# A change to a kernel

A Trainium2 kernel in Tile. Each change is traced through the code before it is run; then its result is given, and at the end why.

## The inputs

From the reference program:

~~~python
kernel_name = 'mk_adaln_attn_ffn_d2_seqx_r4_903e4a'
~~~

The reference program's inputs, by name, type and shape:

~~~text
x: float32 [8, 512, 256]
cond_1024: float32 [8, 256]
L0_cond_weight: float32 [1, 256, 256, 1]
L0_attn_adj_rows: int32 [32768]
L0_attn_adj_cols: int32 [32768]
L0_attn_adj_vals: float32 [32768]
L0_attn_wq: float32 [256, 64]
L0_attn_wk: float32 [256, 64]
L0_attn_wv_w: float32 [256, 256]
L0_attn_wv_b: float32 [256]
L0_attn_qkv_w: float32 [256, 1536]
L0_attn_out_w: float32 [512, 256]
L0_attn_out_b: float32 [256]
L0_attn_conv_w: float32 [8, 1, 33, 1]
L0_cond2_Wx: float32 [256, 1024]
L0_cond2_Wh: float32 [256, 1024]
L0_cond2_b: float32 [1024]
L0_ffn_Wq: float32 [256, 1024]
L0_ffn_bq: float32 [1024]
L0_ffn_Wk: float32 [256, 1024]
L0_ffn_bk: float32 [1024]
L0_ffn_Wv: float32 [256, 1024]
L0_ffn_bv: float32 [1024]
L0_ffn_Wr: float32 [256, 16]
L0_ffn_br: float32 [16]
L0_ffn_Wo: float32 [256, 256]
L0_ffn_bo: float32 [256]
L1_cond_base_up: float32 [256, 256]
L1_cond_base_down: float32 [256, 256]
L1_cond_ln_gamma: float32 [256]
L1_cond_ln_beta: float32 [256]
L1_cond_W1: float32 [256, 256]
L1_cond_bias1: float32 [256]
L1_cond_W2: float32 [256, 8192]
L1_cond_bias2: float32 [8192]
L1_attn_norm_weight: float32 [256]
L1_attn_w_qkv: float32 [3072, 256]
L1_attn_w_out: float32 [256, 1024]
L1_attn_persist_mem: float32 [16, 4, 64]
L1_cond2_Wx: float32 [256, 256]
L1_cond2_Wh: float32 [256, 256]
L1_cond2_b: float32 [256]
L1_ffn_gate_w: float32 [256, 16]
L1_ffn_gate_b: float32 [16]
L1_ffn_shared_wg: float32 [256, 128]
L1_ffn_shared_wu: float32 [256, 128]
L1_ffn_shared_wd: float32 [128, 256]
L1_ffn_experts_wg: float32 [16, 256, 128]
L1_ffn_experts_wu: float32 [16, 256, 128]
L1_ffn_experts_wd: float32 [16, 128, 256]
~~~

## The kernel

This version passes the check below. Parts that the changes do not touch are left out, as marked.

~~~python
from contextlib import ExitStack
import numpy as np
import concourse.bass as bass
import concourse.tile as tile
from concourse import mybir
from concourse.masks import make_causal_mask, make_identity
F32 = mybir.dt.float32
I32 = mybir.dt.int32
U32 = mybir.dt.uint32
AF = mybir.ActivationFunctionType
ALU = mybir.AluOpType
AX = mybir.AxisListType
PSUM = bass.MemoryType.PSUM
DRAM = bass.MemoryType.DRAM
P = 128
B = 8
S = 512
D = 256
# ... lines 19 to 25 stand in the diff
        nc = self.nc
        c = es.enter_context(tc.tile_pool(name="const", bufs=1))
        self.ident = c.tile([P, P], F32, name="ident")
        make_identity(nc, self.ident)
        self.ones = c.tile([P, P], F32, name="ones")
        nc.vector.memset(self.ones, 1.0)
        self.cols = c.tile([P, 10], F32, name="cols")
        nc.sync.dma_start(out=self.cols, in_=inp["cols"])
        self.cond = c.tile([B, D], F32, name="cond")
        nc.sync.dma_start(out=self.cond, in_=inp["cond"])
        self.condT = c.tile([P, 2, B], F32, name="condT")
        condp = c.tile([B, D], F32, name="condp")
        nc.sync.dma_start(out=condp, in_=inp["cond_p"])
        self.h0T = c.tile([P, 2, B], F32, name="h0T")
        self.xT = c.tile([P, 2, B, S], F32, name="xT")
        with tc.tile_pool(name="c_ps", bufs=1, space=PSUM) as ps:
            pt = ps.tile([P, 2, B], F32, name="pt")
            for k in range(2):
                nc.tensor.transpose(pt[:, k, :], self.cond[:, k * P : (k + 1) * P], self.ident[:B, :B])
            nc.vector.tensor_copy(self.condT, pt)
            ph = ps.tile([P, 2, B], F32, name="ph")
            for k in range(2):
                nc.tensor.transpose(ph[:, k, :], condp[:, k * P : (k + 1) * P], self.ident[:B, :B])
            nc.vector.tensor_copy(self.h0T, ph)
    def pool(self, es, name, bufs=1, space=None):
        if space is None:
            return es.enter_context(self.tc.tile_pool(name=name, bufs=bufs))
        return es.enter_context(self.tc.tile_pool(name=name, bufs=bufs, space=space))
def bcast_rows(ap, parts, dims, offset=0):
    return bass.AP(ap.tensor, ap.offset + offset, [[0, parts]] + [list(d) for d in dims])
# ... lines 56 to 59 left out
def nystrom(K, dr, denseT, xgT):
    nc, inp = K.nc, K.inp
    ident, ones = K.ident, K.ones
    mm = nc.tensor.matmul
    H, PR, M = 8, 4, 64
    with ExitStack() as es:
        npool = K.pool(es, "n")
        big = K.pool(es, "n_big", 7)
        sp = K.pool(es, "n_s", 2)
# ... lines 69 to 83 left out
        for hh in range(2):
            r = slice(hh * 64, hh * 64 + 64)
            for pr in range(PR):
                nc.gpsimd.tensor_copy(eyes[r, pr, :], ident[r, r])
# ... lines 88 to 97 left out
        for b in range(B):
            nc.vector.tensor_reduce(
                pooled.rearrange("p c (b m) -> p c b m", b=B)[:, :, b, :],
                denseT[:, :, b, :].rearrange("p c (m l) -> p c m l", l=8),
                AX.X,
                ALU.add,
            )
        qlT = big.tile([P, PR, S], F32, name="qlT", tag="big")
        klT = big.tile([P, PR, S], F32, name="klT", tag="big")
# ... lines 107 to 112 left out
        a2 = big.tile([P, PR, B, M], F32, name="a2", tag="big")
# ... lines 114 to 116 left out
        for pr in range(PR):
# ... lines 118 to 122 left out
            nc.vector.tensor_reduce(st2[:, pr, :], p2, AX.X, ALU.max)
            nc.vector.tensor_tensor(a2[:, pr], p2, st2[:, pr, :].unsqueeze(2).to_broadcast([P, B, M]), ALU.subtract)
            nc.scalar.activation(a2[:, pr], a2[:, pr], AF.Exp)
            nc.vector.tensor_reduce(s2[:, pr], a2[:, pr], AX.X, ALU.add)
            nc.vector.reciprocal(s2[:, pr], s2[:, pr])
            nc.vector.tensor_tensor(a2[:, pr], a2[:, pr], s2[:, pr].unsqueeze(2).to_broadcast([P, B, M]), ALU.mult)
            nc.vector.tensor_reduce(s2[:, pr], a2[:, pr], AX.X, ALU.add)
            pc = pq.tile([2, S], F32, name="pc", tag="pq")
            mm(pc, halves, a2[:, pr].rearrange("p b m -> p (b m)"), start=True, stop=True)
            nc.vector.tensor_reduce(cm[:, pr : pr + 1], pc, AX.X, ALU.max)
        nc.vector.tensor_reduce(mx[:, 0:1], s2.rearrange("p r b -> p (r b)"), AX.X, ALU.max)
        nc.vector.tensor_reduce(mx[0:2, 1:2], cm, AX.X, ALU.max)
        pm = pq.tile([1, 2, P], F32, name="pm", tag="pq")
        for i in range(2):
            nc.tensor.transpose(pm[:, i, :], mx[:, i : i + 1], ident)
        m12 = npool.tile([1, 2], F32, name="m12")
        nc.vector.tensor_reduce(m12, pm, AX.X, ALU.max)
# ... lines 140 to 153 left out
        X = npool.tile([P, PR, M], F32, name="X")
        nc.vector.tensor_copy(X, a2[:, :, 0, :])
        pX = pairs(X, eyes, "pX")
        XT = npool.tile([P, PR, M], F32, name="XT")
        nc.scalar.copy(XT, pX)
        Z = zp.tile([P, PR, M], F32, name="Z", tag="Z")
        ZT = zp.tile([P, PR, M], F32, name="ZT", tag="ZT")
        nc.vector.tensor_scalar(Z, XT, rs, None, ALU.mult)
        nc.vector.tensor_scalar(ZT, X, rs, None, ALU.mult)
        for it in range(6):
            py = pairs(XT, Z, "py")
            pyt = pairs(Z, XT, "pyt")
            T = zp.tile([P, PR, M], F32, name="T", tag="T")
            YT = zp.tile([P, PR, M], F32, name="YT", tag="YT")
            nc.vector.scalar_tensor_tensor(T, py, -1.0, eye[:, 0], ALU.mult, ALU.add)
            nc.scalar.copy(YT, pyt)
            for n in (1, 2):
                px = pairs(YT, T, "px")
                T = zp.tile([P, PR, M], F32, name="T", tag="T")
# ... lines 173 to 175 left out
            Z = zp.tile([P, PR, M], F32, name="Z", tag="Z")
# ... lines 177 to 179 left out
        qT = big.tile([P, PR, S], F32, name="qT", tag="big")
        kT = big.tile([P, PR, S], F32, name="kT", tag="big")
# ... lines 182 to 187 left out
        v = big.tile([P, 4, S], F32, name="v", tag="big")
# ... lines 189 to 194 left out
        for pr in range(PR):
# ... lines 196 to 202 left out
            nc.vector.tensor_reduce(nm, p3, AX.X, ALU.max, negate=True)
            nc.scalar.activation(e3, p3, AF.Exp, bias=nm, accum_out=sm)
            nc.vector.reciprocal(sm, sm)
            pt3 = pt_.tile([P, 4, P], F32, name="pt3", tag="pt")
            for c in range(4):
                nc.tensor.transpose(pt3[:, c, :], e3[:, c * P : (c + 1) * P], ident)
# ... lines 209 to 216 left out
        a1T = big.tile([P, PR, S], F32, name="a1T", tag="big")
        for c in range(4):
            a1 = sp.tile([P, PR, 2, M], F32, name="a1")
            mx1 = sp.tile([P, 2, PR], F32, name="mx1")
            for hh in range(2):
# ... lines 222 to 225 left out
                nc.vector.tensor_reduce(mx1[:, hh, :], p1, AX.X, ALU.max)
                nc.vector.tensor_tensor(a1[:, :, hh, :], p1, mx1[:, hh, :].unsqueeze(2).to_broadcast([P, PR, M]), ALU.subtract)
# ... lines 228 to 230 left out
            nc.vector.tensor_reduce(sm1, a1f, AX.X, ALU.add)
            nc.vector.reciprocal(sm1, sm1)
            nc.gpsimd.tensor_tensor(a1f, a1f, sm1.unsqueeze(2).to_broadcast([P, H, M]), ALU.mult)
            pt1 = pt_.tile([P, PR, P], F32, name="pt1", tag="pt")
            for pr in range(PR):
                nc.tensor.transpose(pt1[:, pr, :], a1[:, pr].rearrange("p h m -> p (h m)"), ident)
# ... lines 237 to 240 left out
        oT = big.tile([P, PR, S], F32, name="oT", tag="big")
        for pr in range(PR):
            po = pp.tile([P, S], F32, name="po", tag="po")
            for hh in range(2):
                r = slice(hh * 64, hh * 64 + 64)
                h = 2 * pr + hh
                for j in range(4):
                    lo, hi = max(0, j * P - 16), min(S, j * P + 144)
                    at = lo - (j * P - 16)
                    mm(po[r, lo:hi], v[:, j, h * 64 : h * 64 + 64], toep[:, h, at : at + hi - lo], start=(j == 0), stop=False, skip_group_check=True)
                mm(po[r, :], W2[r, pr, :], a1T[r, pr, :], start=False, stop=True, skip_group_check=True)
            nc.scalar.copy(oT[:, pr, :], po)
        for dc in range(2):
            pg = ps.tile([P, S], F32, name="pg", tag="mm")
            for pr in range(PR):
                mm(pg, outw[:, pr, dc * P : (dc + 1) * P], oT[:, pr, :], start=(pr == 0), stop=(pr == PR - 1))
            nc.vector.tensor_scalar(xgT[:, dc, :], pg, K.cols[:, dc : dc + 1], None, ALU.add)
def modulated(K, denseT):
    nc, inp = K.nc, K.inp
    ident, xT = K.ident, K.xT
    mm = nc.tensor.matmul
    with ExitStack() as es:
        tp = K.pool(es, "a_wt")
        ep = K.pool(es, "a_e", 8)
        sp = K.pool(es, "a_w", 3)
# ... lines 266 to 269 left out
        for b in range(B):
# ... lines 271 to 274 left out
            et.append(t)
# ... lines 276 to 290 left out
        nc.vector.tensor_copy(sel, ident[0:B, 0:B].unsqueeze(2).to_broadcast([B, B, P]))
        for b in range(B):
# ... lines 293 to 297 left out
            for dc in range(2):
                pd = ps.tile([P, 2, D], F32, name="pd", tag="mm")
                for lh in range(2):
                    at = lh * 256 + dc * P
                    for k in range(2):
                        mm(pd[:, lh, :], et[b][:, k, at : at + P], wn[:, k, :], start=(k == 0), stop=(k == 1))
                (nc.scalar.copy if dc else nc.vector.tensor_copy)(denseT[:, dc, b, :].rearrange("p (o lh) -> p lh o", lh=2), pd)
        for b in range(B):
            for dc in range(2):
                pt = ps.tile([P, 2, 2, P], F32, name="pt", tag="mm")
                for k in range(2):
                    for lh in range(2):
                        at = lh * 256 + dc * P
                        nc.tensor.transpose(pt[:, k, lh, :], et[b][:, k, at : at + P], ident)
                nc.scalar.copy(xT[:, dc, b, :].rearrange("p (k i lh) -> p k lh i", k=2, lh=2), pt)
def edge_sums(K, enc0, ps, pq, dr, alpha):
    nc, inp = K.nc, K.inp
    mm = nc.tensor.matmul
    NE = E // P
    with ExitStack() as es:
        xp = K.pool(es, "x")
        sp = K.pool(es, "x_s", 3)
        rows = xp.tile([P, NE], I32, name="rows")
# ... lines 321 to 363 left out
        for c in range(NE):
            nc.gpsimd.indirect_dma_start(
                out=gath[:, c : c + 1],
                out_offset=None,
                in_=sdr[:, :],
                in_offset=bass.IndirectOffsetOnAxis(ap=idx[:, c : c + 1], axis=0),
# ... lines 370 to 372 left out
        GR = 16
        for g in range(NE // GR):
# ... lines 375 to 382 left out
            for c in range(GR):
                at = g * GR + c
# ... lines 385 to 395 left out
        nc.vector.tensor_reduce(nmA, pr, AX.X, ALU.max, negate=True)
# ... lines 397 to 402 left out
    mm = nc.tensor.matmul
# ... lines 404 to 460 left out
    for _ in range(5):
# ... lines 462 to 477 left out
def lstm(K, hT, rest, weights, extra):
    nc, inp = K.nc, K.inp
    ident, xT = K.ident, K.xT
    mm = nc.tensor.matmul
    STT = nc.vector.scalar_tensor_tensor
    XB = GT
    RB = 8
    with ExitStack() as es:
        wp = K.pool(es, "l_w")
        sp = K.pool(es, "l_s", 3)
        rp = K.pool(es, "l_r", 2)
        xp = K.pool(es, "l_xw", 2)
# ... lines 490 to 499 left out
        X = sp.tile([P, 4, 2, B], F32, name="X", tag="X")
        nc.vector.memset(X[:, 3], 0.0)
        def project(t0):
            xw = xp.tile([P, 1024], F32, name="xw", tag="xw")
            px = psx.tile([P, 1024], F32, name="px", tag="px")
            xc = xp.tile([P, 2, P], F32, name="xc", tag="xc")
# ... lines 506 to 524 left out
        for _ in proj:
# ... lines 526 to 528 left out
        ring = None
        seed(0, xw)
        E = mybir.EngineType
        es.enter_context(K.tc.manual_schedule(engines={E.PE, E.Activation, E.DVE}))
        for t in range(S):
            if t % RB == 0:
                last = ring
                ring = rp.tile([P, RB, 2, B], F32, name="ring", tag="ring")
# ... lines 537 to 546 left out
            G = sp.tile([P, 4, 2, 32], F32, name="G", tag="G")
# ... lines 548 to 554 left out
            X = sp.tile([P, 4, 2, B], F32, name="X", tag="X")
# ... lines 556 to 571 left out
        for _ in extra:
            pass
def routed_heads(K, hT, T):
    nc, inp = K.nc, K.inp
    ident, ones, xT = K.ident, K.ones, K.xT
    mm = nc.tensor.matmul
    NH, NA = 16, 4
    with ExitStack() as es:
# ... lines 580 to 584 left out
        sp = K.pool(es, "f_s", 4)
# ... lines 586 to 601 left out
        nc.vector.tensor_reduce(nm, lg, AX.X, ALU.max, negate=True)
# ... lines 603 to 605 left out
        top = wp.tile([B, 8], F32, name="top")
        topi = wp.tile([B, 8], U32, name="topi")
        nc.vector.max(out=top, in_=lg)
        nc.vector.max_index(out=topi, in_max=top, in_values=lg)
# ... lines 610 to 650 left out
        W, Q, V, SM, ET, OT = {}, {}, {}, {}, {}, {}
        def gather(b):
            w = gp.tile([P, 2, NA, 192], F32, name="w", tag="w")
            bs = gp.tile([P, 4, 3], F32, name="bs", tag="bs")
            for k in range(2):
                for s in range(NA):
                    nc.gpsimd.indirect_dma_start(
                        out=w[:, k, s, :],
                        out_offset=None,
                        in_=inp["moh_w"],
                        in_offset=bass.IndirectOffsetOnAxis(ap=wof[:, b, k, s : s + 1], axis=0),
                    )
            for i in range(4):
                nc.gpsimd.indirect_dma_start(
                    out=bs[:, i, :],
                    out_offset=None,
                    in_=inp["moh_b"],
                    in_offset=bass.IndirectOffsetOnAxis(ap=bof[:, b, i : i + 1], axis=0),
# ... lines 669 to 695 left out
        def values(b):
            w = W[b][0]
            v = V[b] = qp.tile([P, 4, NA, 64], F32, name="v", tag="v")
            for cc in range(2):
                pv = pj.tile([P, 2, NA, 64], F32, name="pv", tag="pj")
                for c in range(2):
                    at = (2 * cc + c) * P
# ... lines 703 to 722 left out
        def transposes(b, c):
            sm = SM.pop((b, c))
            ET[b, c] = []
            for a in range(NA):
                pt = ptr.tile([P, 4, P], F32, name="pt", tag="pt")
# ... lines 728 to 746 left out
                px = pj.tile([P, S], F32, name="px", tag="pj")
# ... lines 748 to 784 left out
        self.down = load_kp(nc, wp, inp["base_down"], "down", D)
# ... lines 786 to 805 left out
def adaptive_hidden(K, hT):
    nc, inp = K.nc, K.inp
    mm = nc.tensor.matmul
    with ExitStack() as es:
# ... lines 810 to 821 left out
        nc.vector.tensor_reduce(st[:, 0:1], K.cond, AX.X, ALU.add)
# ... lines 823 to 831 left out
        pt = ps.tile([P, 2, B], F32, name="pt", tag="ps")
        for k in range(2):
            nc.tensor.transpose(pt[:, k, :], xm[:, k * P : (k + 1) * P], K.ident[:B, :B])
        nc.vector.tensor_copy(cT, pt)
# ... lines 836 to 842 left out
    mm = nc.tensor.matmul
    with ExitStack() as es:
        sp = K.pool(es, "d_s", 2)
# ... lines 846 to 860 left out
class Attention:
    def __init__(self, K, T, es):
        self.K, self.T, nc = K, T, K.nc
# ... lines 864 to 869 left out
        self.rp = K.pool(es, "t_r", 3)
# ... lines 871 to 873 left out
        self.sp = K.pool(es, "t_s", 4)
# ... lines 875 to 879 left out
    def bank(self, shape, name):
        return self.pmm.tile(shape, F32, name=name, tag="mm")
    def adapt(self, b):
        K, T, nc, mm = self.K, self.T, self.K.nc, self.K.nc.tensor.matmul
# ... lines 884 to 887 left out
        for dst, base, lhs, rhs in ((Wd, T.down, 2, 3), (Wu, T.up, 1, 0)):
# ... lines 889 to 899 left out
    def residual(self, b):
        K, nc, mm = self.K, self.K.nc, self.K.nc.tensor.matmul
        y = self.yp.tile([P, 2, S], F32, name="y")
        for m in range(2):
            py = self.bank([P, S], "py")
            for k in range(2):
                mm(py, self.Wu[:, k, m * P : (m + 1) * P], self.mid[:, k, :], start=(k == 0), stop=(k == 1))
            nc.vector.tensor_tensor(y[:, m, :], py, K.xT[:, m, b, :], ALU.add)
        self.y = y
    def norm(self, b):
        K, nc, mm, y = self.K, self.K.nc, self.K.nc.tensor.matmul, self.y
# ... lines 911 to 921 left out
    def rotated(self, b, g, i):
        K, T, nc, mm = self.K, self.T, self.K.nc, self.K.nc.tensor.matmul
# ... lines 924 to 928 left out
        A, R = [], []
        for h in range(2):
# ... lines 931 to 933 left out
            a = self.rp.tile([P, S], F32, name="ra", tag="ra")
            r = self.rp.tile([P, S], F32, name="rr", tag="rr")
            nc.vector.tensor_tensor(a, pp, T.cos, ALU.mult)
            nc.vector.tensor_tensor(r, pp, T.sin, ALU.mult)
            A.append(a)
            R.append(r)
        nc.gpsimd.tensor_tensor(t[:, 0, off : off + S], A[0], R[1], ALU.subtract)
        nc.gpsimd.tensor_tensor(t[:, 1, off : off + S], A[1], R[0], ALU.add)
    def values(self, b, g):
        T, nc, mm = self.T, self.K.nc, self.K.nc.tensor.matmul
        v = self.v[b, g] = self.vp.tile([P, 4, D], F32, name="v", tag="v")
        for cc in range(2):
            pv = self.bank([P, 2, D], "pv")
            for i in range(2):
                at = (2 * cc + i) * P
                for k in range(2):
                    mm(pv[:, i, :], self.hn[b][:, k, at : at + P], T.wqkv[:, k, 2048 + g * D : 2048 + (g + 1) * D], start=(k == 0), stop=(k == 1))
            nc.scalar.copy(v[:, 2 * cc : 2 * cc + 2, :], pv)
    def scores(self, b, g, c):
        T, nc, mm = self.T, self.K.nc, self.K.nc.tensor.matmul
# ... lines 954 to 956 left out
        at = slice(c * P, n)
        lo = 4 if c == 3 else 0
        pe = [self.psc.tile([P, S], F32, name="pe", tag="pe") for _ in range(4)]
        for h in range(2):
            for a in range(4):
                r = slice(32 * a, 32 * a + 32)
                mm(pe[a][:, 0 : w - lo], q[r, h, at], k[r, h, lo:w], start=(h == 0), stop=(h == 1))
        sm = [self.mp.tile([P, 4 + S], F32, name="sm", tag="sm") for _ in range(4)]
        nm = self.sp.tile([P, 4], F32, name="nm", tag="nm")
        su = self.sp.tile([P, 4], F32, name="su", tag="su")
        if lo:
            pp = self.bank([P, 4, 4], "ppm")
            for h in range(2):
                mm(pp.rearrange("p a m -> p (a m)"), q[:, h, at], T.pmkd[:, g, h], start=(h == 0), stop=(h == 1))
            first = self.sp.tile([P, 4], F32, name="first", tag="first")
            for a in range(4):
                nc.vector.tensor_scalar(sm[a][:, 0:4], pp[:, a, :], -1.0 / 8.0, None, ALU.mult)
            nc.vector.tensor_reduce(first, pp, AX.X, ALU.max)
            nc.vector.tensor_scalar(first, first, -1.0 / 8.0, None, ALU.mult)
        for a in range(4):
            nc.vector.tensor_tensor_reduce(
                out=sm[a][:, lo:w], in0=pe[a][:, 0 : w - lo], in1=T.mask[:, S - n + lo : 4 + S], scale=-1.0 / 8.0,
                scalar=first[:, a : a + 1] if lo else 3.0e38, op0=ALU.add, op1=ALU.min, accum_out=nm[:, a : a + 1],
# ... lines 980 to 986 left out
        if g == 0:
            self.pme[b, c] = self.sp.tile([P, 16, 4], F32, name="pme", tag=f"pme{c}", bufs=2)
# ... lines 989 to 991 left out
    def transposes(self, b, g, c):
        K, nc = self.K, self.K.nc
        sm = self.sm.pop((b, g, c))
        eT = self.eT[b, g, c] = []
        for a in range(4):
            pt = self.ptr.tile([P, 4, P], F32, name="pt", tag="pt")
            for j in range(c + 1):
                nc.tensor.transpose(pt[:, j, :], sm[a][:, 4 + j * P : 4 + (j + 1) * P], K.ident)
            t = self.ep.tile([P, 4, P], F32, name="eT", tag="eT")
            (nc.scalar.copy if a == 3 else nc.vector.tensor_copy)(t[:, 0 : c + 1, :], pt[:, 0 : c + 1, :])
            eT.append(t)
    def average(self, b, g, c):
        nc, mm = self.K.nc, self.K.nc.tensor.matmul
        eT, v = self.eT.pop((b, g, c)), self.v[b, g]
# ... lines 1006 to 1014 left out
    def output(self, b, dc):
        K, T, nc, mm = self.K, self.T, self.K.nc, self.K.nc.tensor.matmul
        if dc == 0:
            pt = self.bank([64, 4, P], "ptm")
            for c in range(4):
                nc.tensor.transpose(pt[:, c, :], self.pme.pop((b, c)).rearrange("p h m -> p (h m)"), K.ident)
            self.eM = self.yp.tile([64, S], F32, name="eM")
            nc.vector.tensor_copy(self.eM, pt.rearrange("p c q -> p (c q)"))
        o = slice(dc * P, dc * P + P)
        px = self.bank([P, S], "px")
# ... lines 1025 to 1029 left out
def l1_attention(K, T):
    with ExitStack() as es:
        A = Attention(K, T, es)
        A.adapt(0)
        A.residual(0)
        A.norm(0)
        for i in (1, 0):
            A.rotated(0, 0, i)
        A.values(0, 0)
        units = [(b, g, c) for b in range(B) for g in range(4) for c in range(4)]
        for n in range(len(units) + 2):
            if n < len(units):
                b, g, c = units[n]
                A.scores(b, g, c)
                nb, ng = (b, g + 1) if g < 3 else (b + 1, 0)
                if nb < B:
                    if c == 0:
                        A.rotated(nb, ng, 1)
                    elif c == 1:
                        A.rotated(nb, ng, 0)
                    elif c == 2:
                        A.values(nb, ng)
                if c == 3 and g < 3 and b + 1 < B:
                    (A.adapt, A.residual, A.norm)[g](b + 1)
            if 0 < n <= len(units):
                A.transposes(*units[n - 1])
            if n > 1:
                A.average(*units[n - 2])
                b, g, c = units[n - 2]
                if b and g == 0 and c < 2:
                    A.output(b - 1, c)
        for dc in range(2):
            A.output(B - 1, dc)
# ... lines 1063 to 1078 stand in the diff
            if k == 1:
                M.later(lambda n=n, px=px: K.nc.vector.tensor_tensor(M.xw[:, n, :], px, M.rbias, ALU.add))
            yield 1
def rnn_seed(K, M, t):
    pick = K.ident.rearrange("p (b t) -> p t b", b=B)
    for j in range(4):
        K.nc.tensor.matmul(
            M.pg[t % 2][32 * j : 32 * j + B], pick[:, t % XB, :], M.xw[:, t // XB, 64 * j : 64 * j + 64], start=True, stop=False
        )
def rnn_step(K, M, t):
    nc, mm = K.nc, K.nc.tensor.matmul
    at = t % XB
    if at == 0:
        M.last, M.ring = M.ring, M.rg.tile([P, XB, 2, 32], F32, name="ring", tag="ring")
    pg = M.pg[t % 2]
    for k in range(2):
        hp = K.h0T[:, k, :] if t == 0 else (M.ring[:, at - 1, k, 0:B] if at else M.last[:, XB - 1, k, 0:B])
        for j in range(4):
            mm(pg[32 * j : 32 * j + B], hp, M.wh[:, k, 64 * j : 64 * j + 64], start=False, stop=(k == 1))
    if t + 1 < S:
# ... lines 1099 to 1118 stand in the diff
        xc = chunk_x(K, M, t0 // XB, "xc")
        hk = [hT[:, k].rearrange("p b t -> p (b t)") for k in range(2)]
        yield 0
        yield 0
        po = M.pd.tile([P, D + NE], F32, name="po", tag="pd")
# ... lines 1124 to 1139 stand in the diff
        mm(pw[:, 0], M.wg[:, 1, :], hk[1], start=False, stop=True)
        for k in range(2):
            mm(pw[:, 1], M.wu[:, k, :], hk[k], start=(k == 0), stop=(k == 1))
# ... lines 1143 to 1150 stand in the diff
        later(lambda: nc.vector.tensor_tensor(a, pw[:, 1], a, ALU.mult))
        yield 0
        yield 0
        pd = M.pd.tile([P, D], F32, name="pd", tag="pd")
        mm(pd, a, M.wd, start=True, stop=False)
        yield 1
# ... lines 1157 to 1163 stand in the diff
                acc.rearrange("p (j k r) -> p j k r", j=4, k=2),
                pd.rearrange("p (j k r) -> p j k r", j=4, k=2),
                hr.rearrange("p (k j r) -> p j k r", j=4, k=2),
                ALU.add,
            )
# ... lines 1169 to 1176 stand in the diff
        for i in range(2):
            nc.vector.tensor_tensor(
                oh[i], M.iota.unsqueeze(1).to_broadcast([P, C, NE]), ti[:, :, i : i + 1].to_broadcast([P, C, NE]), ALU.is_equal
            )
        yield 0
        both = rp("both", [C, NE])
        nc.vector.tensor_tensor(both, oh[0], oh[1], ALU.add)
        run, half = rp("run", [C + 1, NE]), rp("half", [C + 1, NE])
        nc.vector.memset(run[:, 0, :], 0.0)
# ... lines 1186 to 1192 stand in the diff
            if d == 2:
                yield 0
        run = src
        yield 0
        pk = M.psx.tile([P, C + 1, NE], F32, name="pk", tag="px")
        mm(pk[:, 0:C, :].rearrange("p c e -> p (c e)"), M.before, both.rearrange("p c e -> p (c e)"), start=True, stop=False)
        mm(pk[:, 0:C, :].rearrange("p c e -> p (c e)"), K.ones, run[:, 0:C, :].rearrange("p c e -> p (c e)"), start=False, stop=True)
        mm(pk[:, C, :], K.ones, run[:, C, :], start=True, stop=True)
        yield 0
        ni, nt, end, base = rp("ni", [NE], I32), rp("nt", [NE]), rp("end", [NE]), rp("base", [NE])
        nc.vector.tensor_scalar(ni, pk[:, C, :], 127.0, None, ALU.add)
        nc.vector.tensor_scalar(ni, ni, 7, None, ALU.arith_shift_right)
        nc.vector.tensor_copy(nt, ni)
        yield 0
        nc.vector.tensor_tensor_scan(end, K.ones[:, 0:NE], nt, 0.0, ALU.mult, ALU.add)
        nc.vector.tensor_tensor(base, end, nt, ALU.subtract)
        nc.vector.tensor_scalar(base, base, float(P), None, ALU.mult)
        yield 0
        rk = rp("rk", [C, NE])
        nc.vector.tensor_tensor(rk, pk[:, 0:C, :], base.unsqueeze(1).to_broadcast([P, C, NE]), ALU.add)
        self.row, rf = rp("row", [C, 2], I32), rp("rf", [C, 2])
        for i in range(2):
            nc.vector.tensor_tensor(oh[i], oh[i], rk, ALU.mult)
            nc.vector.tensor_reduce(rf[:, :, i], oh[i], AX.X, ALU.add)
# ... lines 1217 to 1236 stand in the diff
        yield 0
        nc.vector.tensor_scalar(ex, ex, float(NE - 1), float(P), ALU.min, ALU.mult)
        self.wrow = rp("wrow", [NT], I32)
        nc.vector.tensor_scalar(self.wrow, ex, M.pcol, None, ALU.add)
        rs = rp("rs", [C])
        self.tw = rp("tw", [C, 2])
        nc.vector.tensor_tensor(rs, top[:, :, 0], top[:, :, 1], ALU.add)
        yield 0
# ... lines 1245 to 1259 stand in the diff
            if k == 0:
                T[m] = M.pxt.tile([P, 2, P], F32, name="pt", tag="xt"), M.sp.tile([P, 2, P], F32, name="xT", tag="xT")
            pt, xT = T[m]
            nc.tensor.transpose(pt[:, k, :], X[m][:, k * P : (k + 1) * P], K.ident)
            later(lambda: nc.scalar.copy(xT[:, k, :], pt[:, k, :]))
# ... lines 1265 to 1290 stand in the diff
                nc.sync.dma_start(out=self.ys[m * P : (m + 1) * P, :], in_=y)
# ... lines 1292 to 1302 stand in the diff
                    if m + 1 < NT:
# ... lines 1304 to 1342 stand in the diff
        zero = wp.tile([P, D], F32, name="zero")
        nc.vector.memset(zero, 0.0)
        for i in range(2):
            nc.scalar.dma_start(
                out=M.xs[i].rearrange("(m p) d -> p m d", p=P), in_=zero.unsqueeze(1).to_broadcast([P, M.NT, D])
            )
        M.experts = inp["experts"]
        M.wx = load_kp(nc, wp, inp["rnn_wx"], "wx", 256)
        M.wh = load_kp(nc, wp, inp["rnn_wh"], "wh", 256)
        M.rbias = wp.tile([P, D], F32, name="rbias")
        nc.sync.dma_start(out=M.rbias, in_=inp["rnn_b"].partition_broadcast(P))
        M.wr = load_kp(nc, wp, inp["gate_w"], "wr", 16)
        M.rb = wp.tile([P, 16], F32, name="rb")
        nc.sync.dma_start(out=M.rb, in_=inp["gate_b"].partition_broadcast(P))
        M.wg = load_kp(nc, wp, inp["shared_wg"], "wg", P)
        M.wu = load_kp(nc, wp, inp["shared_wu"], "wu", P)
        M.wd = wp.tile([P, D], F32, name="wd")
        nc.sync.dma_start(out=M.wd, in_=inp["shared_wd"])
        M.iota = wp.tile([P, 16], F32, name="iota")
        M.tile = wp.tile([P, M.NT], F32, name="tile")
        M.pcol = wp.tile([P, 1], F32, name="pcol")
        col = wp.tile([P, P], F32, name="col")
        for t, n, m in ((M.iota, 16, 0), (M.tile, M.NT, 0), (M.pcol, 1, 1), (col, P, 0)):
            nc.gpsimd.iota(t, [[1, n]], base=0, channel_multiplier=m, allow_small_or_imprecise_dtypes=True)
        M.before = wp.tile([P, P], F32, name="before")
        nc.vector.tensor_scalar(M.before, col, M.pcol, None, ALU.is_gt)
        M.out = out
        M.xw = wp.tile([P, S // XB, D], F32, name="xw")
        M.rp = K.pool(es, "m_r", 2)
        M.sp = K.pool(es, "m_s", 4)
        M.wp = K.pool(es, "m_e", 7)
        M.ap = K.pool(es, "m_a", 2)
        M.rg = K.pool(es, "m_rg", 3)
        M.hp = K.pool(es, "m_h", 2)
        M.psx = K.pool(es, "m_px", 1, PSUM)
        psg = K.pool(es, "m_pg", 1, PSUM)
        M.pg = [psg.tile([P, 64], F32, name=f"pg{i}") for i in range(2)]
        for t in M.pg:
            nc.vector.memset(t, 0.0)
        M.pxt = K.pool(es, "m_xt", 1, PSUM)
        M.pgu = K.pool(es, "m_gu", 2, PSUM)
        M.pd = K.pool(es, "m_pd", 2, PSUM)
        M.ring = None
        xc = chunk_x(K, M, 0, "xp")
        px = M.psx.tile([P, D], F32, name="px", tag="px")
        for k in range(2):
            nc.tensor.matmul(px, xc[:, k], M.wx[:, k, :], start=(k == 0), stop=(k == 1))
        nc.vector.tensor_tensor(M.xw[:, 0, :], px, M.rbias, ALU.add)
        due = []
        M.later = due.append
        rnn_seed(K, M, 0)
        E = mybir.EngineType
        def consume():
            now = due[:]
            due.clear()
            for f in now:
                f()
        def advance(queue):
            while queue:
                used = next(queue[0], None)
                if used is not None:
                    return used
                queue.pop(0)
            return 0
# ... lines 1407 to 1440 stand in the diff
    "lstm_wx", "lstm_wh", "lstm_b", "moh_w", "moh_b", "moh_wr", "moh_br", "moh_wo",
    "ada_w1", "ada_w2", "ada_b2", "ln_gamma", "ln_beta", "base_down", "base_upT",
    "w_qkvT", "w_outT", "cos", "sin", "pm_k", "pm_kd", "pm_v",
    "rnn_wx", "rnn_wh", "rnn_b", "gate_w", "gate_b", "shared_wg", "shared_wu", "shared_wd", "experts",
]
def two_layers_kernel(tc, *args):
    inp, out = dict(zip(NAMES, args)), args[-1]
    with ExitStack() as es:
        K = State(tc, inp, es)
        with tc.tile_pool(name="wd", bufs=1, space=DRAM) as dp, ExitStack() as eh:
            wd = dp.tile([B, 8192], F32, name="wd")
            gT = eh.enter_context(tc.tile_pool(name="gT", bufs=1, side="right")).tile([P, 2, B], F32, name="gT")
            el = eh.enter_context(ExitStack())
            def states():
                hp = eh.enter_context(tc.tile_pool(name="hT", bufs=1, side="right"))
                lw = el.enter_context(tc.tile_pool(name="l_w", bufs=1, side="right"))
# ... lines 1457 to 1462 left out
            with ExitStack() as e1:
                T = Layer1(K, e1, wd)
# ... lines 1465 to 1474 left out
def lay_out(i):
# ... lines 1476 to 1482 left out
    def gates(w):
        w = w.reshape(w.shape[:-1] + (4, 4, 64))
        return w[..., [0, 1, 3, 2], :, :].swapaxes(-2, -3).reshape(w.shape[:-3] + (1024,))
    def rank_major(w):
        w = w.reshape(w.shape[:-1] + (4, D, 8)).swapaxes(-1, -2)
        return np.stack([w[..., n, :, F].transpose(1, 2, 0) if n % 2 == 0 and w.ndim > 3 else w[..., n, :, :][..., F] if n % 2 == 0 else w[..., n, :, :] for n in range(4)], -3).reshape(w.shape[:-3] + (-1,))
# ... lines 1489 to 1503 left out
    return dict(
# ... lines 1505 to 1523 left out
        rows=i["L0_attn_adj_rows"],
# ... lines 1525 to 1553 left out
        experts=np.concatenate(
# ... lines 1555 to 1562 left out
def kernel(**inputs):
    import concourse.bacc as _bacc
    from concourse.bass_utils import run_bass_kernel_spmd as _run
# ... lines 1566 to 1568 left out
    for name in NAMES:
        a = np.ascontiguousarray(laid[name])
        arrays[f"in_{name}_dram"] = a
        args.append(nc.dram_tensor(f"in_{name}_dram", a.shape, mybir.dt.from_np(a.dtype), kind="ExternalInput").ap())
    args.append(nc.dram_tensor("out_0_dram", (B, S, D), F32, kind="ExternalOutput").ap())
# ... lines 1574 to 1577 left out
~~~

## The check

Each version is built for the chip and then run in the instruction-level simulator with its race detector on. The run must end, and the outputs must be finite and agree with the reference within bounds. A version can fail by a data race, a semaphore race, a deadlock, NaN or inf, wrong values, a read of memory that it has not written, or a refusal by the build. The simulator fills memory that was never written with NaN and refuses most reads of bytes that still belong to an earlier tile. Tile gives a tile its slot at its first write; tiles of one tag take their slots in the order in which the code first writes them, while other ready work may be reordered; a deadlock over slots is found when the kernel is built.

## Change 1, to the kernel above

~~~diff
--- before.py
+++ after.py
@@ -19,7 +19,6 @@
 E = 32768
 NEG = -1.0e30
 GT = 16
-TB = 128
 class State:
     def __init__(self, tc, inp, es):
         self.tc, self.nc, self.inp = tc, tc.nc, inp
@@ -1063,16 +1062,18 @@
 class Scope:
     pass
 XB = 16
-NB = S // TB
+BLOCKS = (6, 8, 11, 7)
 def chunk_x(K, M, n, tag):
     xc = M.hp.tile([P, 2, P], F32, name=tag, tag=tag)
     for k in range(2):
         K.nc.gpsimd.tensor_copy(xc[:, k].rearrange("p (b t) -> p b t", b=B), K.xT[:, k, :, n * XB : (n + 1) * XB])
     return xc
 def rnn_project(K, M):
+    ahead = chunk_x(K, M, 1, "xp")
     for n in range(1, S // XB):
-        xc = chunk_x(K, M, n, "xp")
-        yield 0
+        xc = ahead
+        if n + 1 < S // XB:
+            ahead = chunk_x(K, M, n + 1, "xp")
         px = M.psx.tile([P, D], F32, name="px", tag="px")
         for k in range(2):
             K.nc.tensor.matmul(px, xc[:, k], M.wx[:, k, :], start=(k == 0), stop=(k == 1))
@@ -1099,20 +1100,26 @@
         rnn_seed(K, M, t + 1)
     h = M.hp.tile([P, 64], F32, name="h", tag="h")
     nc.scalar.activation(h, pg, AF.Tanh)
-    nc.vector.transpose(M.ring[:, at].rearrange("p k b -> p (k b)"), h)
+    M.pace = nc.vector.transpose(M.ring[:, at].rearrange("p k b -> p (k b)"), h)
 class Experts:
     NE = 16
     def __init__(self, K, M, nb):
         self.K, self.M, self.nb = K, M, nb
-        self.xs, self.ys = M.xs[nb % 2], M.ys[nb % 2]
+        self.C, self.first = BLOCKS[nb], sum(BLOCKS[:nb])
+        self.NT = (2 * P * self.C + self.NE * (P - 1)) // P
+        self.xs, self.ys = M.xs[nb % 2], M.ys[nb % 2][0 : self.NT * P]
         self.hr, self.acc = [], []
-        self.top, self.topi = self.rp("top", [8, 8]), self.rp("topi", [8, 8], U32)
+        self.top, self.topi = self.rp("top", [self.C, 8]), self.rp("topi", [self.C, 8], U32)
     def rp(self, name, shape, dt=F32):
-        return self.M.rp.tile([P] + shape, dt, name=name, tag=name)
+        most = {self.C: max(BLOCKS), self.C + 1: max(BLOCKS) + 1, self.NT: 2 * max(BLOCKS) + 15}.get(shape[0], shape[0])
+        return self.M.rp.tile([P, most] + shape[1:], dt, name=name, tag=name)[:, 0 : shape[0]]
+    def paced(self, dma):
+        info = mybir.DependencyInfo(mybir.DependencyClass.Sync, mybir.DependencyReason.SCHED_ONLY)
+        self.K.tc.add_manual_dep(dma.ins, self.M.pace.ins.name, info, reason="one at a time")
     def chunk(self, c, ring):
         K, M, NE = self.K, self.M, self.NE
         nc, mm, later = K.nc, K.nc.tensor.matmul, M.later
-        t0 = self.nb * TB + c * XB
+        t0 = (self.first + c) * XB
         hT = M.hp.tile([P, 2, B, XB], F32, name="hT", tag="hT")
         for k in range(2):
             nc.gpsimd.tensor_copy(hT[:, k], ring[:, :, k, 0:B].rearrange("p t b -> p b t"))
@@ -1124,16 +1131,21 @@
         pr, pt = po[:, D:], po[:, 0:D].rearrange("p (k t) -> p k t", k=2)
         for k in range(2):
             mm(pr, hk[k], M.wr[:, k, :], start=(k == 0), stop=(k == 1))
-        for k in range(2):
-            nc.tensor.transpose(pt[:, k, :], hk[k], K.ident)
-        hr = M.ap.tile([P, D], F32, name="hr", tag="hr", bufs=18)
-        self.hr.append(hr)
         rl = M.sp.tile([P, NE], F32, name="rl", tag="rl")
         def logits():
             nc.vector.tensor_tensor(rl, pr, M.rb, ALU.add)
             nc.scalar.activation(rl, rl, AF.Sigmoid)
+        later(logits)
+        yield 1
+        for k in range(2):
+            nc.tensor.transpose(pt[:, k, :], hk[k], K.ident)
+        hr = M.ap.tile([P, D], F32, name="hr", tag="hr", bufs=16)
+        self.hr.append(hr)
+        def turned():
             nc.scalar.copy(hr, po[:, 0:D])
-        later(logits)
+            nc.vector.max(out=self.top[:, c, :], in_=rl)
+            nc.vector.max_index(out=self.topi[:, c, :], in_max=self.top[:, c, :], in_values=rl)
+        later(turned)
         pw = M.pgu.tile([P, 2, P], F32, name="pw", tag="gu")
         mm(pw[:, 0], M.wg[:, 0, :], hk[0], start=True, stop=False)
         yield 1
@@ -1143,8 +1155,6 @@
         a = M.sp.tile([P, P], F32, name="a", tag="a")
         def act():
             nc.scalar.activation(a, pw[:, 0], AF.Sigmoid)
-            nc.vector.max(out=self.top[:, c, :], in_=rl)
-            nc.vector.max_index(out=self.topi[:, c, :], in_max=self.top[:, c, :], in_values=rl)
             nc.vector.tensor_tensor(a, pw[:, 0], a, ALU.mult)
         later(act)
         yield 1
@@ -1157,7 +1167,7 @@
         pj = pd.rearrange("p (j k r) -> p k j r", j=4, k=2)
         for k in range(2):
             mm(pj[:, k], xc[:, k], K.ident, start=False, stop=(k == 1))
-        acc = M.ap.tile([P, D], F32, name="acc", tag="acc", bufs=22)
+        acc = M.ap.tile([P, D], F32, name="acc", tag="acc", bufs=27)
         self.acc.append(acc)
         later(
             lambda: nc.vector.tensor_tensor(
@@ -1169,8 +1179,8 @@
         )
         yield 1
     def rank(self):
-        K, M, NE, NT, rp, top = self.K, self.M, self.NE, self.M.NT, self.rp, self.top
-        nc, mm, C = K.nc, K.nc.tensor.matmul, TB // XB
+        K, M, NE, NT, C, rp, top = self.K, self.M, self.NE, self.NT, self.C, self.rp, self.top
+        nc, mm = K.nc, K.nc.tensor.matmul
         ti = rp("ti", [C, 2])
         nc.vector.tensor_copy(ti, self.topi[:, :, 0:2])
         oh = [rp(f"oh{i}", [C, NE]) for i in range(2)]
@@ -1186,7 +1196,7 @@
         nc.vector.tensor_copy(run[:, 1 : C + 1, :], both)
         yield 0
         src, dst = run, half
-        for d in (1, 2, 4):
+        for d in (1, 2, 4, 8)[: 3 + (C > 8)]:
             nc.vector.tensor_copy(dst[:, 0:d, :], src[:, 0:d, :])
             nc.vector.tensor_tensor(dst[:, d:, :], src[:, d:, :], src[:, 0 : C + 1 - d, :], ALU.add)
             src, dst = dst, src
@@ -1217,20 +1227,9 @@
             if i == 0:
                 yield 0
         nc.vector.tensor_copy(self.row, rf)
-        group = f"scatter{self.nb}"
-        for c in range(C):
-            for i in range(2):
-                w = nc.gpsimd.indirect_dma_start(
-                    out=self.xs[:, :],
-                    out_offset=bass.IndirectOffsetOnAxis(ap=self.row[:, c, i : i + 1], axis=0),
-                    in_=self.hr[c],
-                    in_offset=None,
-                )
-                K.tc.declare_no_dep(w.ins, group=group, reason="rows of their own")
-                K.tc.add_to_no_dep_group(group, w.ins)
         yield 0
-        le = M.rp.tile([P, NT, NE], F32, name="le", tag="le", bufs=1)
-        nc.vector.tensor_tensor(le, end.unsqueeze(1).to_broadcast([P, NT, NE]), M.tile.unsqueeze(2).to_broadcast([P, NT, NE]), ALU.is_le)
+        le = M.rp.tile([P, 2 * max(BLOCKS) + 15, NE], F32, name="le", tag="le", bufs=1)[:, 0:NT]
+        nc.vector.tensor_tensor(le, end.unsqueeze(1).to_broadcast([P, NT, NE]), M.tile[:, 0:NT].unsqueeze(2).to_broadcast([P, NT, NE]), ALU.is_le)
         yield 0
         ex = rp("ex", [NT])
         nc.vector.tensor_reduce(ex, le, AX.X, ALU.add)
@@ -1245,15 +1244,28 @@
         nc.vector.reciprocal(rs, rs)
         nc.vector.tensor_tensor(self.tw, top[:, :, 0:2], rs.unsqueeze(2).to_broadcast([P, C, 2]), ALU.mult)
         yield 0
+        group = f"scatter{self.nb}"
+        for c in range(C):
+            for i in range(2):
+                w = nc.gpsimd.indirect_dma_start(
+                    out=self.xs[:, :],
+                    out_offset=bass.IndirectOffsetOnAxis(ap=self.row[:, c, i : i + 1], axis=0),
+                    in_=self.hr[c],
+                    in_offset=None,
+                )
+                self.paced(w)
+                K.tc.declare_no_dep(w.ins, group=group, reason="rows of their own")
+                K.tc.add_to_no_dep_group(group, w.ins)
+                yield 0
+                yield 0
     def tiles(self):
-        K, M, NT = self.K, self.M, self.M.NT
+        K, M, NT = self.K, self.M, self.NT
         nc, mm, later = K.nc, K.nc.tensor.matmul, M.later
         W, X, G, A, T = {}, {}, {}, {}, {}
         def fetch(m):
             W[m] = M.wp.tile([P, 768], F32, name="w", tag="w")
-            nc.gpsimd.indirect_dma_start(
-                out=W[m], out_offset=None, in_=M.experts, in_offset=bass.IndirectOffsetOnAxis(ap=self.wrow[:, m : m + 1], axis=0)
-            )
+            row = nc.sync.value_load(self.wrow[0:1, m : m + 1], min_val=0, max_val=(self.NE - 1) * P)
+            nc.sync.dma_start(out=W[m], in_=M.experts[bass.ds(row, P), :])
             X[m] = M.sp.tile([P, D], F32, name="x", tag="x")
             nc.sync.dma_start(out=X[m], in_=self.xs[m * P : (m + 1) * P, :])
         def turn(m, k):
@@ -1265,26 +1277,26 @@
             if k == 1:
                 T.pop(m)
                 X[m] = xT
-        def gate(m, k):
-            if k == 0:
+        def gate(m, g):
+            if g == 0:
                 G[m] = M.pgu.tile([P, 2, P], F32, name="pg", tag="gu")
-            mm(G[m].rearrange("p g i -> p (g i)"), X[m][:, k, :], W[m][:, k * D : (k + 1) * D], start=(k == 0), stop=(k == 1))
-            if k == 1:
+            pg = G[m]
+            for k in range(2):
+                mm(pg[:, g], W[m][:, k * D + g * P : k * D + (g + 1) * P], X[m][:, k, :], start=(k == 0), stop=(k == 1))
+            if g == 0:
+                a = A[m] = M.sp.tile([P, P], F32, name="ea", tag="ea")
+                def silu():
+                    nc.scalar.activation(a, pg[:, 0], AF.Sigmoid)
+                    nc.vector.tensor_tensor(a, pg[:, 0], a, ALU.mult)
+                later(silu)
+            else:
                 X.pop(m)
-                later(lambda: act(m, G.pop(m)))
-        def act(m, pg):
-            a = A[m] = M.sp.tile([P, P], F32, name="ea", tag="ea")
-            nc.scalar.activation(a, pg[:, 0, :], AF.Sigmoid)
-            nc.vector.tensor_tensor(a, pg[:, 0, :], a, ALU.mult)
-            nc.vector.tensor_tensor(a, pg[:, 1, :], a, ALU.mult)
-        def back(m):
-            pa = M.pd.tile([P, P], F32, name="pa", tag="pd")
-            nc.tensor.transpose(pa, A.pop(m), K.ident)
-            aT = A[m] = M.sp.tile([P, P], F32, name="aT", tag="aT")
-            later(lambda: nc.vector.tensor_copy(aT, pa))
+                G.pop(m)
+                a = A[m]
+                later(lambda: nc.vector.tensor_tensor(a, pg[:, 1], a, ALU.mult))
         def down(m):
             py = M.pd.tile([P, D], F32, name="py", tag="pd")
-            mm(py, A.pop(m), W.pop(m)[:, 2 * D : 3 * D], start=True, stop=True)
+            M.last = mm(py, A.pop(m), W.pop(m)[:, 2 * D : 3 * D], start=True, stop=True)
             def keep():
                 y = M.sp.tile([P, D], F32, name="y", tag="y")
                 nc.scalar.copy(y, py)
@@ -1292,11 +1304,10 @@
             later(keep)
         for m in range(3):
             fetch(m)
-        yield 1
         for k in range(2):
             turn(0, k)
         yield 1
-        for m in range(NT + 2):
+        for m in range(NT + 1):
             for n in range(3):
                 if n < 2 and m < NT:
                     gate(m, n)
@@ -1304,39 +1315,38 @@
                         turn(m + 1, n)
                     yield 1
                 if n == 2:
-                    if 0 <= m - 2 < NT:
-                        down(m - 2)
-                    if 0 <= m - 1 < NT:
-                        back(m - 1)
+                    if m:
+                        down(m - 1)
                     if m + 3 < NT:
                         fetch(m + 3)
                     yield 1
     def collect(self):
         K, M, nc = self.K, self.M, self.K.nc
-        C, Y = TB // XB, {}
+        C, Y = self.C, {}
         for c in range(C + 2):
-            if c < C:
-                for i in range(2):
+            for i in range(2):
+                if c < C:
                     y = Y[c, i] = M.sp.tile([P, D], F32, name="yg", tag="yg", bufs=6)
-                    nc.gpsimd.indirect_dma_start(
-                        out=y, out_offset=None, in_=self.ys[:, :], in_offset=bass.IndirectOffsetOnAxis(ap=self.row[:, c, i : i + 1], axis=0)
+                    self.paced(
+                        nc.gpsimd.indirect_dma_start(
+                            out=y, out_offset=None, in_=self.ys[:, :], in_offset=bass.IndirectOffsetOnAxis(ap=self.row[:, c, i : i + 1], axis=0)
+                        )
                     )
-            yield 0
-            yield 0
+                    for _ in range(2 if M.left else 0):
+                        yield 0
+                if c > 1:
+                    acc = self.acc[c - 2]
+                    nc.vector.scalar_tensor_tensor(acc, Y.pop((c - 2, i)), self.tw[:, c - 2, i : i + 1], acc, ALU.mult, ALU.add)
+                yield 0
             if c > 1:
-                acc = self.acc[c - 2]
-                for i in range(2):
-                    nc.vector.scalar_tensor_tensor(acc, Y.pop((c - 2, i)), self.tw[:, c - 2, i : i + 1], acc, ALU.mult, ALU.add)
-                    if i == 0:
-                        yield 0
-                t0 = self.nb * TB + (c - 2) * XB
+                t0 = (self.first + c - 2) * XB
                 nc.sync.dma_start(out=M.out[:, t0 : t0 + XB, :], in_=acc)
 def rnn_moe(K, out):
     nc, inp = K.nc, K.inp
     with ExitStack() as es:
         wp = K.pool(es, "m_w")
         M = Scope()
-        M.NT = (2 * B * TB + 16 * (P - 1)) // P
+        M.NT = 2 * max(BLOCKS) + 15
         dr = K.pool(es, "m_dram", 1, DRAM)
         M.xs = [dr.tile([M.NT * P, D], F32, name=f"xs{i}") for i in range(2)]
         M.ys = [dr.tile([M.NT * P, D], F32, name=f"ys{i}") for i in range(2)]
@@ -1407,34 +1417,39 @@
         big, ranks, chunks, gathers = [rnn_project(K, M)], [], [], []
         def ranked(x):
             yield from x.rank()
-            for _ in range(20):
+            for _ in range(4):
                 yield 0
             big.append(tiled(x))
         def tiled(x):
             yield from x.tiles()
             gathers.append(x.collect())
+        def chunk(x, c, ring):
+            yield from x.chunk(c, ring)
+            if c == x.C - 1:
+                ranks.append(ranked(x))
+        M.left = True
+        nb, at = -1, 0
         with K.tc.manual_schedule(engines={E.PE, E.Activation, E.DVE}):
             for t in range(S):
-                at = t % XB
-                if t % TB == 0:
-                    blk = Experts(K, M, t // TB)
+                if t % XB == 0:
+                    if t == XB * sum(BLOCKS[: nb + 1]):
+                        nb += 1
+                        block, at = Experts(K, M, nb), 0
                 rnn_step(K, M, t)
                 consume()
                 advance(ranks)
                 advance(gathers)
                 advance(chunks) or advance(big)
-                if at == XB - 1:
-                    chunks.append(blk.chunk(t % TB // XB, M.ring))
-                    if t % TB == TB - 1:
-                        def late(x=blk, ring=M.ring):
-                            yield from x.chunk(TB // XB - 1, ring)
-                            ranks.append(ranked(x))
-                        chunks[-1] = late()
+                if t % XB == XB - 1:
+                    chunks.append(chunk(block, at, M.ring))
+                    at += 1
             while chunks or ranks or big or gathers:
                 consume()
+                M.left = bool(chunks or ranks or big)
                 advance(ranks)
                 advance(gathers)
-                advance(chunks) or advance(big)
+                if advance(chunks) or advance(big):
+                    M.pace = M.last
             consume()
 NAMES = [
     "x", "cond", "cond_p", "cols", "weightT", "qkv_w", "out_w", "wq", "wk", "wv_w", "conv", "rows", "cols_i", "vals",
~~~

### Trace

1. The diff, hunk by hunk.
   - `TB` and `NB` go; `BLOCKS = (6, 8, 11, 7)`.
   - `rnn_project` takes `xc` one chunk ahead, tag "xp" in `M.hp` (bufs 2).
   - `rnn_step` stores the DVE transpose in `M.pace`.
   - `Experts` gets `C`, `first` and `NT`; `ys` is sliced; `rp` allocates the maximum shape and slices it; `paced` adds a manual Sync dependency.
   - `chunk` splits logits from transposes; tag "hr" bufs go 18 to 16, "acc" 22 to 27.
   - `rank` scans with d up to 8; scatters move to its end, paced.
   - `fetch` uses `value_load` plus a plain sync DMA with a dynamic slice.
   - `gate` computes the transposed product; `back` goes; `down` follows one tile later.
   - `collect` is paced; the driver tracks `nb`, `at`, `M.left` and `M.last`.

2. Blocks. 6+8+11+7 = 32 and S/XB = 32. `first` = 0, 6, 14, 25. At t=0, `XB*sum(BLOCKS[:0])` = 0, so nb becomes 0. At t=96 the test is `sum(BLOCKS[:1])`=6, giving 96. Next come 224 and 400. After nb=3 the sum is 32, 512, which is never reached. `at` ends at C-1 in each block, so the `ranks.append` fires once per block. `rnn_step` has its own local `at`. The new generator `chunk` does not shadow the method `x.chunk`.

3. NT = (256C + 2032)//128 = 2C+15 (2032/128 = 15.875). C=6 gives 27, 8 gives 31, 11 gives 37, 7 gives 29. The maximum is 37 = `2 * max(BLOCKS) + 15`. The worst number of tiles is a sum of ceilings: at most floor((256C+16·127)/128), the same value. `self.row` stays below NT·128, so the `ys` slice holds every gathered row.

4. Does the dict in `rp` collide? Keys are C, C+1, NT; shape[0] values are C, C+1, 16, NT. For C=6 the keys are 6, 7, 27; C=8: 8, 9, 31; C=11: 11, 12, 37; C=7: 7, 8, 29. 16 is never a key, so "ni", "nt", "end" and "base" keep 16. Slices after `[:, 0:n]` give partition strides of the full tile with contiguous inner dims, so `rearrange("p c e -> p (c e)")` on `both` and `run[:, 0:C]` merges.

5. Scan. There are C+1 entries with the first zero. For C=11 there are 12 entries, and d=1,2,4,8 covers 16. For C=8 there are 9 entries, where d=1,2,4 covers windows of 8: entry 8 sums entries 1..8, which is all. The slice `(1,2,4,8)[:3+(C>8)]` gives 4 only for C=11. `dst[:, d:, :]` on a sliced tile ends at C+1, and `src[:, 0:C+1-d]` matches. The result is right. `run = src` follows.

6. `pk` is [P, 12, 16] F32: 768 bytes, within a bank. For C=11, `pk[:, 0:C]` is start=True over 176 columns and then `pk[:, C]` start=True. The second clears bits only after the first group has closed. That is sound.

7. `rnn_project`. Generator start: `ahead` for 1 is written, then for 2 before the matmul on 1. Tag "xp" has 2 bufs in `M.hp`. Writing chunk 3 waits for the matmuls on chunk 1, issued earlier on PE; the code order holds. The prologue's chunk 0 took the first slot; chunk 2 waits for its matmul, which is already emitted. No cycle. Does the projection stay ahead of the steps? `rnn_seed(t+1)` at t=15 reads `xw[:,1]`. The project yields 1 for each k with one `advance` per step, so chunk n is done by about step 2n, with nothing in `chunks` before t=15. For n=1: the vector add is queued at t=1 and runs in `consume` at t=2. By t=15 about n=8 is done. Afterwards chunks use some steps: each chunk yields roughly 5 truthy slots per 16 steps, while its `yield 0` falls to `big`. All 31 are done within about 90 steps, and n is needed only at 16n. Closed.

8. `chunk` yields. Slot list: 0, 0, then a yield after logits. `po` tag "pd" holds `pr` at columns 256..271 and `pt` at 0..255: [P,272] F32 is 1088 bytes, one bank. Logits are read by the DVE from `pr` in the next `consume`, before that trip's `advance`. The transposes then write `pt` in the same bank. Each transpose clears the bank's bits, but `pr` has finished accumulating and its data stays. Cross-engine order of bank accesses is tracked per bank. In `turned`, `rl` after Sigmoid is read by `nc.vector.max`; Tile adds the semaphore. `act` no longer reads `rl`.

9. Is `top` for the last chunk emitted before `rank` reads it? `ranks.append` comes after the chunk generator is exhausted; `turned` was consumed several steps earlier. `hr` is also written there. Yes.

10. "hr" bufs 16. Live hr entries: block b's are held until its scatters, at the end of `rank`, while the next block's chunks allocate. Block 2 (11) plus block 3: rank begins at about t=400+10. Rank's yields number about 13, plus 44 for scatters, so scatters finish within about 70 steps, t≈480. Block 3 chunks by then: those starting at 415, 431, 447, 463, so 4 or 5; 11+5 = 16. Slots also free progressively: scatter c is emitted at about 4c steps in. The 17th hr overall after block 2's first needs its first scatter emitted, which is so by about t≈430. Blocks 1+2: 8 + few. Closed.

11. "acc" bufs 27. acc is held until `collect` of the block. Block 0: 6 accs; tiles run after projection. Is there a deadlock if block 0's collect is late? The 28th acc is chunk index 27 (block 3, chunk 2), at t≈16·28=448+~8. It needs acc 0's output DMA emitted beforehand, else its write waits on a reader emitted later. Block 0: rank begins about t=96+9=105, takes 13+24+4 steps to ≈146. Tiles: 1 + 28·3 = 85 truthy slots; chunks take about 5 of 16, leaving 11 of 16, so ≈124 steps, ending ≈270. Collect then ends by ≈320. Block 1: rank from 233, about 49 steps, ready at 282; tiles 97 slots, ≈141 steps, to ≈423; collect emits acc 6..13 over about 52 steps to ≈475. Chunk 27 needs acc 0, chunk 31 needs acc 4. Total accs are 32, so only the first 5 slots are reused, and they belong to block 0. Closed.

12. Double-buffered rp tags (2 bufs): block 2's `top` and `row` reuse block 0's. Block 2 is constructed at t=224, writing `top` at about t=245; block 0's `top` was last read in rank at ≈118. Block 2's `row`, `wrow` and `tw` are written at rank, ≈t=412; block 0's readers ended ≈320. Block 3's `row` is written at ≈t=530, in the final loop, after block 1's collect at ≈475. In that loop gathers advance as well: the last reader at ≈475 comes first. Block 2's `tw` in block 3: different slot. Closed.

13. `value_load` on sync of `self.wrow[0:1, m:m+1]`, I32, values expert·128 + partition 0 = expert·128, because `M.pcol` is 0 in partition 0. `ex` is capped at 15, so the value is at most 1920 = `(self.NE - 1) * P`. Rows row..row+127 equal the old indirect rows `ex*128+p`. The DMA goes out on the same engine as the register. Register use of about 124 loads: the layer's allocation is automatic. How the load reads and whether it carries a bounds check, the Trainium skill does not say.

14. `gate`. Before: out[i, g·128+f] = sum of xT[k][d,i]·W[d, k·256+gf]. Now lhsT is the W slice [d, f] and rhs xT [d, i], giving out[f, i]; columns `k * D + g * P` match. a[f,i] is directly the lhsT for `down`: out[i, D] = sum over f of a[f,i]·W[f, 512:768]. Right. g=0 closes its group before g=1 opens in the bank. `silu` reads pg[:,0] while PE writes pg[:,1] in one bank: `consume` emits silu before gate(m,1), so bank tracking orders them. `X.pop(m)` at g=1 comes after both k uses. For `turn(m+1,n)`, `T` and `xT` persist; copies consumed next trip precede gate(m+1,0).

15. `down(m-1)` at n==2 of trip m: the final product was queued at gate(m-1,1), consumed before. At m=NT, n=0,1 do nothing, no yield; down(NT-1) comes at n=2 straight after gate(NT-1,1)'s trip and others. Good. W bufs 7, live about 4; pgu 2 bufs are shared with `pw`. `G[m]` spans two slots; a chunk may interleave one `pw`, whose readers are deferred. `pw` allocated, then after the chunk G resumes: `pg` was first written before pw; next G takes a slot whose product is already emitted. Chunks run without big in between except at `yield 0`, fine.

16. Is `M.pace` legal and acyclic? `paced(dma)` makes the Pool DMA wait for the last emitted DVE transpose. It is emitted earlier, so the edge points backwards. In the tail `M.pace = M.last`, a matmul emitted earlier; `M.last` is set once any down ran, long before. `mm` returns an instruction with `.ins`, as the DMA's return does. A Sync edge with a PE instruction is of the same kind. `M.pace` at first use exists.

17. Scatter ordering. `declare_no_dep` for the group omits edges among scatters only; rows are distinct. `fetch` of `xs` on sync depends on all scatters, which are emitted before `tiled` starts. `xs[nb%2]` for block 2 is scattered at ≈430, after block 0's fetches; WAR is tracked. Stale xs rows from block 0 lie in padding: finite, and never gathered. `ys` rows: collect reads only written ones.

18. Collect. "yg" bufs 6: Y live for c, c-1, c-2 is 6. At trip c, i=0 allocates Y[c,0] while (c-2,0), (c-2,1), (c-1,0), (c-1,1) are live: 5 in all. i=1: pop (c-2,0) has occurred. Fits. `gathers` and `ranks` also share "row" and "tw", closed in step 12.

19. SBUF growth: acc +5 KiB, hr −2 KiB, rp somewhat larger (`oh0`, `oh1`, `both`, `rk`, `run`, `half`: 3·64·2 bytes each, about 2.3 KiB), `le` 6 tiles·64 (old NT 31 to 37) 384 bytes, freed nothing elsewhere. About 6 KiB net; the total is not formed here: `xT` is 32 KiB, `m_w` about 32+ for `xw`, 21 for `w`, acc 27, hr 16. That partial sum is about 128 KiB against roughly 208.

20. Weighing. Block arithmetic, scan depth, transposed gate and slot lifetimes all close. The riskiest new access is the register-addressed weight load, closed by `min(…, NE-1)` and `max_val=(self.NE - 1) * P`; the manual Sync edges come second, and they only point at earlier instructions. The forecast is a pass, with residual risk in the manual edges or the dynamic slice.

Verdict before the run: it passes the check (chance of passing: 77 in 100).

### Result

The version passed the check. It also gave the right result on a Trainium2 chip.

## Why change 1 passed

A near version deadlocked:

~~~text
DeadlockException: Deadlock detected!
Tile xc_40898 (needed by I-40899, InstTensorCopy from kernel.py::1069) is waiting for a slot of tag 'xc' (without tag= or offset=, a tile's tag is its name) of pool 'm_h' (bufs=2); all of that tag's slots are held by xc_40268, xc_40603.
Tile xp_40389 (needed by I-40390, InstTensorCopy from kernel.py::1069) is waiting for a slot of tag 'xp' (without tag= or offset=, a tile's tag is its name) of pool 'm_h' (bufs=2); all of that tag's slots are held by xp_40178, xp_40243.
Tile pk_40215 (needed by I-40216, InstMatmult from kernel.py::1206) is waiting for a slot of tag 'px' of pool 'm_px' (bufs=1); all of that tag's slots are held by px_40198.
[cut]
~~~

From that version to this one:

~~~diff
--- before.py
+++ after.py
@@ -1070,7 +1070,9 @@
     return xc
 def rnn_project(K, M):
+    ahead = chunk_x(K, M, 1, "xp")
     for n in range(1, S // XB):
-        xc = chunk_x(K, M, n, "xp")
-        yield 0
+        xc = ahead
+        if n + 1 < S // XB:
+            ahead = chunk_x(K, M, n + 1, "xp")
         px = M.psx.tile([P, D], F32, name="px", tag="px")
         for k in range(2):
@@ -1106,5 +1108,5 @@
         self.C, self.first = BLOCKS[nb], sum(BLOCKS[:nb])
         self.NT = (2 * P * self.C + self.NE * (P - 1)) // P
-        self.xs, self.ys = M.xs[nb % 2], M.ys[nb % 2]
+        self.xs, self.ys = M.xs[nb % 2], M.ys[nb % 2][0 : self.NT * P]
         self.hr, self.acc = [], []
         self.top, self.topi = self.rp("top", [self.C, 8]), self.rp("topi", [self.C, 8], U32)
~~~

The risky spot is `pk = M.psx.tile(..., tag="px")` in `rank`, which shares one slot (bufs=1) with the projection's `px`. PE is in `manual_schedule`, so it keeps code order.

In the near version, `xc = chunk_x(...)` followed by `yield 0` costs three trips per chunk, 93 in all. By hand count, with each block chunk taking five trips, the projection runs to about t=127. `BLOCKS[0]` = 6 starts the first `rank` at t=106, and its fifth advance emits the `pk` matmul at t=110. The projection emitted `k == 0` at t=109, and `advance(ranks)` comes before `advance(big)`, so `pk` falls between the two halves of `px`. It waits for the slot, while `px` is freed only by an add that needs the `k == 1` matmul queued behind `pk`. The message agrees: `pk_40215` waits on `px_40198`, and the `xp` wait likely follows from this.

`xc = ahead` without the `yield 0` needs 62 trips. The last `k == 1` is at t=81 and its add at t=82, 28 trips before `pk`. The kernel before the change kept that `yield 0`, but `TB = 128` started its first `rank` after t=128.

The rule comes from the code and the message. The trip numbers are hand counts, not a run's output.

The trace in hindsight. The forecast was right, but the deciding risk was not tested. Step 7 has the useful fact, "All 31 are done within about 90 steps" (recounted: t=81). It compares this only with the reads of `xw`, never with the first `rank`. Step 6 checks the size and bits of `pk` but not its one-slot tag "px".

Step 11 is false twice. "1 + 28·3 = 85" should be 1 + 27·3 + 1 = 83, since the last trip yields once, as step 15 itself says. "97 slots" should be 95. Its conclusion on acc stands.

Step 16 is wrong that `M.last` is simply set "once any down ran, long before": `rnn_step` puts the previous ring tile under the same name whenever `at == 0`, for the last time at t=496. By hand count the tiles of block 2 run from about t=471, so a `down` stores a matmul there again before the tail reads it.

Step 19 is wrong that nothing is freed elsewhere: with `back` goes the tag "aT" of `M.sp`, four slots of 512 bytes, or 2 KiB, so the net growth is about 4 KiB and not 6.

The result settles the doubts on `value_load`, the manual edges and space. Step 13 rested partly on unknown allocation, and step 19 on a partial sum.

To carry over. When a change alters block lengths or yields of interleaved generators on an engine kept in code order, list every tile that shares a one-slot tag. Then count the trips to see whether one generator can emit its first write between another's first matmul and last read.
